# Output staging buffer and store handshake of the quantised FFN phase

A Trainium2 kernel in raw Bass, reviewed for correctness before it was run.

## The reference

~~~python
import numpy as np
import jax
import jax.numpy as jnp
def _softmax(x, axis=-1):
    return jax.nn.softmax(x, axis=axis)
def _gelu(x):
    return jax.nn.gelu(x, approximate=True)
def _silu(x):
    return jax.nn.silu(x)
def _sigmoid(x):
    return jax.nn.sigmoid(x)
def _layernorm(x, axis=-1, eps=1e-05):
    m = jnp.mean(x, axis=axis, keepdims=True)
    v = jnp.var(x, axis=axis, keepdims=True)
    return (x - m) / jnp.sqrt(v + eps)
def _scatter_add(tgt, idx, src, axis=0):
    return tgt.at[idx].add(src)
def _segment_sum(src, seg, n):
    return jax.ops.segment_sum(src, seg, n)
kernel_name = 'mk_flamingo_gated_d2_seqx_r4_1506d0'
def setup_inputs(seed: int=0):
    np.random.seed(seed)
    _w = jnp.asarray
    def _rec_inputs():
        import jax
        import jax.numpy as jnp
        _rk = jax.random.key(seed)
        x = -0.000125 + 0.9999 * jax.random.normal(jax.random.fold_in(_rk, 1), (8, 256, 1024), jnp.float32)
        _lenS = 256 - jax.random.randint(jax.random.fold_in(_rk, 7), (8,), 0, max(1, 256 // 4) + 1, jnp.int32)
        _lenS2 = 256 - jax.random.randint(jax.random.fold_in(_rk, 8), (8,), 0, max(1, 256 // 4) + 1, jnp.int32)
        _ctx_4096P = jax.random.normal(jax.random.fold_in(_rk, 11), (8, 16, 1024), jnp.float32)
        _ctx_4096c = jax.random.dirichlet(jax.random.fold_in(_rk, 511), 0.3 * jnp.ones((16,), jnp.float32), (8, 256))
        _ctx_4096t = jnp.einsum('bsk,bkd->bsd', _ctx_4096c, _ctx_4096P)
        _ctx_4096t = _ctx_4096t * jax.lax.rsqrt(jnp.mean(jnp.square(_ctx_4096t)) + 1e-12) * 0.953939
        ctx_4096 = -1.52775e-05 + 0.999936 * (_ctx_4096t + 0.3 * jax.random.normal(jax.random.fold_in(_rk, 611), (8, 256, 1024), jnp.float32))
        _g = jax.random.normal(jax.random.fold_in(_rk, 9001), (2, 2), jnp.float32)
        _g = jnp.sign(_g) * jnp.maximum(jnp.abs(_g), 1.0) + (_g == 0) * 1.0
        g_xattn = _g[0]
        g_ffn = _g[1]
        return (x, ctx_4096, g_xattn, g_ffn)
    x, ctx_4096, g_xattn, g_ffn = _rec_inputs()
    def _L0_xattn_setup():
        import jax, jax.numpy as jnp
        import numpy as np
        H = 8
        C = 2
        def _autocorrelation(Q, K, V):
            B, L, D = Q.shape
            d = D // H
            q = Q.reshape(B, L, H, d).transpose(0, 2, 1, 3)
            k = K.reshape(B, L, H, d).transpose(0, 2, 1, 3)
            v = V.reshape(B, L, H, d).transpose(0, 2, 1, 3)
            qf = jnp.fft.fft(q, axis=2)
            kf = jnp.fft.fft(k, axis=2)
            corr = jnp.fft.ifft(qf * jnp.conj(kf), axis=2).real
            topk = int(C * np.log(L))
            w, idx = jax.lax.top_k(corr.transpose(0, 1, 3, 2), topk)
            w = jax.nn.softmax(w, axis=-1)
            pos = jnp.arange(L)[:, None]
            out = jnp.zeros_like(v)
            for i in range(topk):
                g = jnp.minimum(idx[:, :, None, :, i] + pos, L - 1)
                out = out + w[:, :, None, :, i] * jnp.take_along_axis(v, g, axis=2)
            return out.transpose(0, 2, 1, 3).reshape(B, L, D)
        key = jax.random.key(seed)
        k1, k2, k3 = jax.random.split(key, 3)
        B, L, D = (16, 128, 1024)
        Q = jax.random.normal(k1, (B, L, D), dtype=jnp.float32)
        K = jax.random.normal(k2, (B, L, D), dtype=jnp.float32)
        V = jax.random.normal(k3, (B, L, D), dtype=jnp.float32)
        return {'Q': Q, 'K': K, 'V': V}
    _L0_xattn_all = _L0_xattn_setup()
    _L0_xattn_in = {k: v for k, v in _L0_xattn_all.items() if k in ()}
    del _L0_xattn_all
    def _L0_ffn_setup():
        import jax, jax.numpy as jnp
        import numpy as np
        NUM_EXPERTS = 16
        TOP_K = 2
        INTER = 112
        key = jax.random.key(seed)
        k1, k2, k3, k4, k5 = jax.random.split(key, 5)
        B, S, H = (4, 512, 1024)
        scale = 0.02
        return {'hid': jax.random.normal(k1, (B, S, H), dtype=jnp.float32), 'gate_w': jax.random.normal(k2, (NUM_EXPERTS, H), dtype=jnp.float32) * scale, 'u': jax.random.normal(k3, (NUM_EXPERTS * INTER, H), dtype=jnp.float32) * scale, 'g': jax.random.normal(k4, (NUM_EXPERTS * INTER, H), dtype=jnp.float32) * scale, 'd': jax.random.normal(k5, (H, NUM_EXPERTS * INTER), dtype=jnp.float32) * scale}
    _L0_ffn_all = _L0_ffn_setup()
    _L0_ffn_in = {k: v for k, v in _L0_ffn_all.items() if k in ('gate_w', 'u', 'g', 'd')}
    del _L0_ffn_all
    def _L1_xattn_setup():
        import jax, jax.numpy as jnp
        import numpy as np
        TEXT_DIM = 1024
        FEATURE_DIM = 1024
        def _xavier_uniform(key, shape):
            fan_in, fan_out = (shape[1], shape[0])
            limit = float(np.sqrt(6.0 / (fan_in + fan_out)))
            return jax.random.uniform(key, shape, jnp.float32, -limit, limit)
        key = jax.random.key(seed)
        k1, k2, k3, k4 = jax.random.split(key, 4)
        text = jax.random.normal(k1, (8, 512, TEXT_DIM), jnp.float32)
        features = jax.random.normal(k2, (8, 144, FEATURE_DIM), jnp.float32)
        Wq = _xavier_uniform(k3, (FEATURE_DIM, TEXT_DIM))
        bq = jnp.zeros((FEATURE_DIM,), jnp.float32)
        Wk = _xavier_uniform(k4, (FEATURE_DIM, FEATURE_DIM))
        bk = jnp.zeros((FEATURE_DIM,), jnp.float32)
        return {'text': text, 'features': features, 'Wq': Wq, 'bq': bq, 'Wk': Wk, 'bk': bk}
    _L1_xattn_all = _L1_xattn_setup()
    _L1_xattn_in = {k: v for k, v in _L1_xattn_all.items() if k in ('Wq', 'bq', 'Wk', 'bk')}
    del _L1_xattn_all
    def _L1_ffn_setup():
        import jax, jax.numpy as jnp
        import numpy as np
        H = 1024
        I = 512
        SWIGLU_LIMIT = 10.0
        QMAX = 127.0
        def _quantize_weight(w):
            s = jnp.maximum(jnp.max(jnp.abs(w), axis=1) / QMAX, 1e-08)
            q = jnp.clip(jnp.round(w / s[:, None]), -QMAX, QMAX)
            return (q.astype(jnp.float32), s.astype(jnp.float32))
        def _dynamic_quant(x, inv_smooth):
            xs = x.astype(jnp.float32) * inv_smooth
            scale = jnp.maximum(jnp.max(jnp.abs(xs), axis=-1, keepdims=True) / QMAX, 1e-08)
            q = jnp.clip(jnp.round(xs / scale), -QMAX, QMAX)
            return (q, scale)
        def _quant_gemm(q, x_scale, w_q, w_scale):
            acc = q @ w_q.T
            return acc * x_scale * w_scale[None, :]
        key = jax.random.key(seed)
        ks = jax.random.split(key, 4)
        x = jax.random.normal(ks[0], (2, 1024, H), dtype=jnp.float32)
        w_gate, s_wgate = _quantize_weight(jax.random.normal(ks[1], (I, H)) * 0.02)
        w_up, s_wup = _quantize_weight(jax.random.normal(ks[2], (I, H)) * 0.02)
        w_down, s_wdown = _quantize_weight(jax.random.normal(ks[3], (H, I)) * 0.02)
        inv_gate = jnp.ones((H,), jnp.float32)
        inv_up = jnp.ones((H,), jnp.float32)
        inv_inter = jnp.ones((I,), jnp.float32)
        return {'x': x, 'w_gate': w_gate, 's_wgate': s_wgate, 'w_up': w_up, 's_wup': s_wup, 'w_down': w_down, 's_wdown': s_wdown, 'inv_gate': inv_gate, 'inv_up': inv_up, 'inv_inter': inv_inter}
    _L1_ffn_all = _L1_ffn_setup()
    _L1_ffn_in = {k: v for k, v in _L1_ffn_all.items() if k in ('w_gate', 's_wgate', 'w_up', 's_wup', 'w_down', 's_wdown', 'inv_gate', 'inv_up', 'inv_inter')}
    del _L1_ffn_all
    return {'x': x, 'ctx_4096': ctx_4096, 'g_xattn': g_xattn, 'g_ffn': g_ffn, 'L0_ffn_gate_w': _L0_ffn_in['gate_w'], 'L0_ffn_u': _L0_ffn_in['u'], 'L0_ffn_g': _L0_ffn_in['g'], 'L0_ffn_d': _L0_ffn_in['d'], 'L1_xattn_Wq': _L1_xattn_in['Wq'], 'L1_xattn_bq': _L1_xattn_in['bq'], 'L1_xattn_Wk': _L1_xattn_in['Wk'], 'L1_xattn_bk': _L1_xattn_in['bk'], 'L1_ffn_w_gate': _L1_ffn_in['w_gate'], 'L1_ffn_s_wgate': _L1_ffn_in['s_wgate'], 'L1_ffn_w_up': _L1_ffn_in['w_up'], 'L1_ffn_s_wup': _L1_ffn_in['s_wup'], 'L1_ffn_w_down': _L1_ffn_in['w_down'], 'L1_ffn_s_wdown': _L1_ffn_in['s_wdown'], 'L1_ffn_inv_gate': _L1_ffn_in['inv_gate'], 'L1_ffn_inv_up': _L1_ffn_in['inv_up'], 'L1_ffn_inv_inter': _L1_ffn_in['inv_inter']}
def reference(x, ctx_4096, g_xattn, g_ffn, L0_ffn_gate_w, L0_ffn_u, L0_ffn_g, L0_ffn_d, L1_xattn_Wq, L1_xattn_bq, L1_xattn_Wk, L1_xattn_bk, L1_ffn_w_gate, L1_ffn_s_wgate, L1_ffn_w_up, L1_ffn_s_wup, L1_ffn_w_down, L1_ffn_s_wdown, L1_ffn_inv_gate, L1_ffn_inv_up, L1_ffn_inv_inter):
    import jax
    import jax.numpy as jnp
    def _L0_xattn_ref(Q, K, V):
        import jax, jax.numpy as jnp
        import numpy as np
        H = 8
        C = 2
        def _autocorrelation(Q, K, V):
            B, L, D = Q.shape
            d = D // H
            q = Q.reshape(B, L, H, d).transpose(0, 2, 1, 3)
            k = K.reshape(B, L, H, d).transpose(0, 2, 1, 3)
            v = V.reshape(B, L, H, d).transpose(0, 2, 1, 3)
            qf = jnp.fft.fft(q, axis=2)
            kf = jnp.fft.fft(k, axis=2)
            corr = jnp.fft.ifft(qf * jnp.conj(kf), axis=2).real
            topk = int(C * np.log(L))
            w, idx = jax.lax.top_k(corr.transpose(0, 1, 3, 2), topk)
            w = jax.nn.softmax(w, axis=-1)
            pos = jnp.arange(L)[:, None]
            out = jnp.zeros_like(v)
            for i in range(topk):
                g = jnp.minimum(idx[:, :, None, :, i] + pos, L - 1)
                out = out + w[:, :, None, :, i] * jnp.take_along_axis(v, g, axis=2)
            return out.transpose(0, 2, 1, 3).reshape(B, L, D)
        return _autocorrelation(Q, K, V)
    def _L0_ffn_ref(hid, gate_w, u, g, d):
        import jax, jax.numpy as jnp
        import numpy as np
        NUM_EXPERTS = 16
        TOP_K = 2
        INTER = 112
        B, S, H = hid.shape
        x = hid.reshape(-1, H)
        bs = x.shape[0]
        logits = x @ gate_w.T
        probs = jax.nn.softmax(logits.astype(jnp.float32), axis=-1)
        vals, idx = jax.lax.top_k(probs, TOP_K)
        vals = vals / jnp.sum(vals, axis=-1, keepdims=True)
        rows = jnp.arange(bs)[:, None]
        w = jnp.zeros((bs, NUM_EXPERTS), dtype=jnp.float32).at[rows, idx].set(vals)
        w = w.astype(x.dtype)
        gate_out = (x @ g.T).reshape(bs, NUM_EXPERTS, INTER)
        up_out = (x @ u.T).reshape(bs, NUM_EXPERTS, INTER)
        h = jax.nn.silu(gate_out) * up_out
        d_r = d.reshape(H, NUM_EXPERTS, INTER)
        out = jnp.einsum('bei,hei,be->bh', h, d_r, w)
        return out.reshape(B, S, H)
    def _L1_xattn_ref(text, features, Wq, bq, Wk, bk):
        import jax, jax.numpy as jnp
        import numpy as np
        TEXT_DIM = 1024
        FEATURE_DIM = 1024
        def _xavier_uniform(key, shape):
            fan_in, fan_out = (shape[1], shape[0])
            limit = float(np.sqrt(6.0 / (fan_in + fan_out)))
            return jax.random.uniform(key, shape, jnp.float32, -limit, limit)
        Q = jnp.einsum('btx,dx->btd', text, Wq) + bq
        K = jnp.einsum('bpx,dx->bpd', features, Wk) + bk
        scale = 1.0 / jnp.sqrt(jnp.asarray(K.shape[-1], K.dtype))
        scores = jnp.einsum('btd,bpd->btp', Q, K) * scale
        attn = jax.nn.softmax(scores, axis=-1)
        attended = jnp.einsum('btp,bpd->btd', attn, features)
        return attended
    def _L1_ffn_ref(x, w_gate, s_wgate, w_up, s_wup, w_down, s_wdown, inv_gate, inv_up, inv_inter):
        import jax, jax.numpy as jnp
        import numpy as np
        H = 1024
        I = 512
        SWIGLU_LIMIT = 10.0
        QMAX = 127.0
        def _quantize_weight(w):
            s = jnp.maximum(jnp.max(jnp.abs(w), axis=1) / QMAX, 1e-08)
            q = jnp.clip(jnp.round(w / s[:, None]), -QMAX, QMAX)
            return (q.astype(jnp.float32), s.astype(jnp.float32))
        def _dynamic_quant(x, inv_smooth):
            xs = x.astype(jnp.float32) * inv_smooth
            scale = jnp.maximum(jnp.max(jnp.abs(xs), axis=-1, keepdims=True) / QMAX, 1e-08)
            q = jnp.clip(jnp.round(xs / scale), -QMAX, QMAX)
            return (q, scale)
        def _quant_gemm(q, x_scale, w_q, w_scale):
            acc = q @ w_q.T
            return acc * x_scale * w_scale[None, :]
        orig_shape = x.shape
        x_flat = x.reshape(-1, H).astype(jnp.bfloat16)
        qg, sg = _dynamic_quant(x_flat, inv_gate)
        qu, su = _dynamic_quant(x_flat, inv_up)
        gate_out = _quant_gemm(qg, sg, w_gate, s_wgate)
        up_out = _quant_gemm(qu, su, w_up, s_wup)
        inter = jax.nn.silu(gate_out) * up_out
        inter = jnp.clip(inter, -SWIGLU_LIMIT, SWIGLU_LIMIT).astype(jnp.bfloat16)
        qi, si = _dynamic_quant(inter, inv_inter)
        out = _quant_gemm(qi, si, w_down, s_wdown)
        return out.reshape(orig_shape)
    x = x + jnp.tanh(g_xattn[0]) * _L0_xattn_ref(_layernorm(x, axis=-1), ctx_4096, ctx_4096)
    x = x + jnp.tanh(g_ffn[0]) * _L0_ffn_ref(_layernorm(x, axis=-1), L0_ffn_gate_w, L0_ffn_u, L0_ffn_g, L0_ffn_d)
    x = x + jnp.tanh(g_xattn[1]) * _L1_xattn_ref(_layernorm(x, axis=-1), ctx_4096, L1_xattn_Wq, L1_xattn_bq, L1_xattn_Wk, L1_xattn_bk)
    x = x + jnp.tanh(g_ffn[1]) * _L1_ffn_ref(_layernorm(x, axis=-1), L1_ffn_w_gate, L1_ffn_s_wgate, L1_ffn_w_up, L1_ffn_s_wup, L1_ffn_w_down, L1_ffn_s_wdown, L1_ffn_inv_gate, L1_ffn_inv_up, L1_ffn_inv_inter)
    return x
_drawn_inputs = setup_inputs
def setup_inputs(seed=0):
    import zlib
    import numpy as np
    out = dict(_drawn_inputs(seed))
    spreads = {'g_ffn': (-1.0, 0.6),
     'L1_xattn_bq': (0.0, 0.514),
     'L1_xattn_bk': (0.0, 0.8),
     'L1_ffn_inv_gate': (1.0, 0.6),
     'L1_ffn_inv_up': (1.0, 0.6),
     'L1_ffn_inv_inter': (1.0, 0.6)}
    factors = {'L0_ffn_gate_w': 2.73,
     'L1_ffn_s_wgate': 6.142,
     'L1_ffn_s_wup': 6.843,
     'L1_ffn_s_wdown': 5.833}
    for name, (base, spread) in spreads.items():
        noise = np.random.default_rng([zlib.crc32(name.encode()), seed]).standard_normal(out[name].shape)
        drawn = base * np.exp(spread * noise) if base else spread * noise
        out[name] = jnp.asarray(drawn.astype(out[name].dtype))
    for name, factor in factors.items():
        out[name] = (out[name] * factor).astype(out[name].dtype)
    return out
~~~

## The kernel before

This version failed with a semaphore race:

~~~text
SemaphoreRace: Pool (I-11318) waits for semaphore $196 qf_stored >= 16, which can be met by SP (I-9905) (incremented it to 16) and also by SP (I-9905) (incremented it to 32): on hardware the wait may pass after either.
~~~

Parts that the change does not touch are left out, as marked.

~~~python
from contextlib import ExitStack, contextmanager
import numpy as np
import concourse.bass as bass
from concourse import mybir
from concourse.alu_op_type import AluOpType as ALU
F32 = mybir.dt.float32
F32R = mybir.dt.float32r
BF16 = mybir.dt.bfloat16
I32 = mybir.dt.int32
U32 = mybir.dt.uint32
ACT = mybir.ActivationFunctionType
AX_X = mybir.AxisListType.X
P = 128
B, L, D = 8, 256, 1024
TILES = B * L // P
KD = D // P
EPS = 1e-5
TOPK = int(2 * np.log(L))
LOWEST = -3.0e38
MAGIC = 12582912.0
@contextmanager
def phase_semaphores(nc, reuse=False):
    held = []
    def take(name):
        held.append(nc.alloc_semaphore(name=name))
# ... lines 26 to 74 left out
ROWS_AT, LAST_AT, LAGS_AT, LAG_AT, POS_AT, SIGN_AT = 0, 4 * P, 7 * P, 11 * P, 11 * P + 2 * L, 19 * P + 2 * L
TABLE_COLS = SIGN_AT + P
def mirrored(x):
    return np.concatenate([x[:, :P], x[:, P:][:, ::-1]], 1)
def lag_attention(nc, x, ctx, gate, tables, Wq, Wq_home, X, scales_after, produced):
    C = 512
    with ExitStack() as ctx_:
        def sb(name, shape, dt=F32):
            return ctx_.enter_context(nc.sbuf_tensor("la_" + name, shape, dt))
# ... lines 84 to 86 left out
        bank = [ctx_.enter_context(nc.psum_tensor(f"la_bank{i}", [P, 512], F32)) for i in range(8)]
# ... lines 88 to 137 left out
        U = 2 * B
# ... lines 139 to 158 left out
        def _(sp):
            def load_x(b):
                at_least(sp, x_in, 16 * b)
                sp.dma_start(X[:, bass.ds(2 * b, 2), :], x[bass.ds(b, 1)].rearrange("o (j p) d -> p (o j) d", p=P)).then_inc(x_in, 16)
            def load_v(u, b, h):
                at_least(sp, s["spec_v2"], u - 1)
                src = ctx[bass.ds(b, 1), :, h * C:(h + 1) * C].rearrange("o (j p) c -> p (o j) c", p=P)
                sp.dma_start(v_raw[:, h, :, :], src).then_inc(v_in[h], 16)
            load_x(0)
# ... lines 168 to 174 left out
            def fill(tile):
                sp.dma_start(produced[bass.ds(tile * P, P), :], zeros[:]).then_inc(s["filled"], 16)
            sp.wait_ge(s["zeroed"], 1)
            FEWEST = 2 * B * L // P
# ... lines 179 to 254 left out
        def _(act):
# ... lines 256 to 258 left out
            def normalise(u, b, h, j):
                at_least(act, s["spec_q"], u)
                tile = 2 * b + j
                xs = X[:, bass.ds(tile, 1), halfsl(h)]
                act.wait_ge(norm.ready, b + 1)
                scale, bias = norm.scale[:, bass.ds(tile, 1)], norm.shift[:, bass.ds(tile, 1)]
                act.activation(q_n[:, j, :], xs, ACT.Identity, scale=scale, bias=bias).then_inc(s["q_ready"], 1)
            def spectra(u, odd):
                def to(kind, rows=P):
                    return vs[0:rows, bass.ds(u % 3, 1), kind, :].rearrange("p o c -> p (o c)")
                if not odd:
                    at_least(act, s["spec_v1"], u + 1)
# ... lines 271 to 326 left out
        def _(dve):
# ... lines 328 to 333 left out
            def v_spectrum(u, kind):
                return vs[:, bass.ds(u % 3, 1), kind, :].rearrange("p o c -> p (o c)")
            def c_products(u, h):
                at_least(dve, s["spec_q"], u + 1)
# ... lines 338 to 376 left out
            PER_UNIT = {"top_chain": 20, "wdone2": 4}
# ... lines 378 to 391 left out
            def add(u, b, h, j):
                at_least(dve, s["out_pe"], 2 * u + j + 1)
                xs = X[:, bass.ds(2 * b + j, 1), halfsl(h)]
                dve.scalar_tensor_tensor(out=xs, in0=bank[4 + j][:].rearrange("p (a c) -> p a c", a=1), scalar=tg[:, 0:1], in1=xs,
                                         op0=ALU.mult, op1=ALU.add).then_inc(s[f"added{j}"], 1)
            def lags(u, earlier, between):
                for name, each in PER_UNIT.items():
# ... lines 399 to 507 left out
EXPERTS, INTER = 16, 112
UP_COLS = 2 * INTER
MAX_TILES = 2 * B * L // P + EXPERTS
ROW_TILES = MAX_TILES + 4
class BatchScale:
    LINKS = 2
    STEPS = 8
    def __init__(self, nc, ctx, tag):
        def sb(name, shape):
            return ctx.enter_context(nc.sbuf_tensor(f"{tag}_{name}", shape, F32))
# ... lines 518 to 530 left out
    def on_pool(self, pool, b, n=None):
# ... lines 532 to 547 left out
        pool.tensor_tensor(self.other, self.half, self.half, ALU.mult).then_inc(self.taken, 1)
        pool.tensor_tensor(self.scale[:, bass.ds(2 * b, 2)], self.now, self.one, ALU.mult)
        pool.tensor_tensor(self.shift[:, bass.ds(2 * b, 2)], self.var, self.now, ALU.mult).then_inc(self.ready, 1)
        pool.wait_ge(self.ready, n + 1)
    def variance(self, dve, X, b, n=None):
        n = b if n is None else n
        dve.memset(self.spare, 0.0)
        for j in range(2):
            for g in range(2):
                x = X[:, bass.ds(2 * b + j, 1), g * 512:(g + 1) * 512].rearrange("p o d -> p (o d)")
                last = dve.bn_stats(self.stats[:, j, g, :], x)
        last.then_inc(self.chain, 1)
# ... lines 560 to 565 left out
EARLY = 7
SUMS_AT = 1
LIST_AT = 4
# ... lines 569 to 575 left out
def route(nc, gate_wT, X, norm, normal, listed, slots, weights, first_tile, Wk, W, M32, bk, bq,
          shift, key_bias, constant):
    with ExitStack() as ctx:
        def sb(name, shape, dt=F32):
            return ctx.enter_context(nc.sbuf_tensor("rt_" + name, shape, dt))
# ... lines 581 to 583 left out
        RING = 4
        bank = [ctx.enter_context(nc.psum_tensor(f"rt_bank{i}", [P, 512], F32)) for i in range(8)]
# ... lines 586 to 618 left out
        s = {n: sem(n) for n in names}
        stored = [sem(f"stored{i}") for i in range(RING)]
        norm.signal_with(sem)
        block = ctx.enter_context(nc.Block())
        @block.sync
        def _(sp):
# ... lines 625 to 630 left out
            for t in range(TILES):
                sp.wait_ge(s["xn_ready"], t + 1)
                sp.dma_start(normal[t * P:(t + 1) * P, :], xn[:, t % RING, :]).then_inc(stored[t % RING], 16)
                if t % 2 == 1 and t // 2 + 1 < KD:
                    load_part(t // 2 + 1)
            for i in range(RING):
                sp.wait_ge(stored[i], 16 * (TILES // RING))
        @block.gpsimd
        def _(pool):
# ... lines 640 to 654 left out
        def _(act):
            def normalise(t):
                if t >= RING:
                    act.wait_ge(s["turned"], t - RING + 1)
                    act.wait_ge(stored[t % RING], 16 * (t // RING))
                if t == TILES - 2:
                    act.wait_ge(norm.ready, 1)
# ... lines 662 to 682 left out
        def _(dve):
# ... lines 684 to 757 left out
            PAIRS = 2 * TILES
# ... lines 759 to 762 left out
            for i in range(RING):
                dve.wait_ge(stored[i], 16 * (TILES // RING))
            for g in range(2):
                some = slice(g * TILES, (g + 1) * TILES)
# ... lines 767 to 833 left out
def experts(nc, gate_up, down, normal, listed, produced, first_tile, W, M32, M, features_T, fT, fT_parts):
    with ExitStack() as ctx:
        held = ctx.enter_context(phase_semaphores(nc))
        def sb(name, shape, dt=F32):
            return ctx.enter_context(nc.sbuf_tensor("ex_" + name, shape, dt))
        def sem(name):
            return held("ex_" + name)
        bank = [ctx.enter_context(nc.psum_tensor(f"ex_bank{i}", [P, 512], F32)) for i in range(8)]
        SLOTS = 3
# ... lines 843 to 861 left out
        BESIDE = KD + 4
# ... lines 863 to 867 left out
        def _(sp):
# ... lines 869 to 877 left out
            for e in range(EXPERTS):
                lo, hi = bounds(sp, e)
                with sp.Fori(lo, hi) as g:
                    row = sp.snap(g * P)
                    sp.wait_ge(s["y_dve"], g + 2)
                    sp.dma_start(produced[bass.ds(row, P), :], y[:]).then_inc(s["y_st"], 16)
                if e + SLOTS < EXPERTS:
                    load(e + SLOTS)
            sp.wait_ge(s["all_stored"], 1)
        @block.gpsimd
        def _(pool):
# ... lines 889 to 893 left out
            def gather(g, half):
# ... lines 895 to 897 left out
                else:
                    reached = 2 * g + 1
                pool.tensor_tensor(current[:, half:half + 1], listed[:, bass.ds(g, 1)], nought[:], ALU.add).then_inc(s["current"], 1)
                pool.wait_ge(s["current"], reached)
                pool.tensor_tensor(spare[:], nought[:], nought[:], ALU.add).then_inc(s["current"], 1)
                pool.indirect_dma_start(out=xr[:, half, :], out_offset=None, in_=normal,
                                        in_offset=bass.IndirectOffsetOnAxis(ap=current[:, half:half + 1], axis=0)).then_inc(arrived[half], 16)
            def landed(g, half, n):
                pool.wait_ge(arrived[half], 16 * n)
# ... lines 907 to 956 left out
        def _(dve):
# ... lines 958 to 962 left out
            def hold(g):
                dve.wait_ge(s["rows_ready"], g + 1)
                at_least(dve, s["turned"], 2 * g)
                dve.tensor_copy(xs, xr[:, bass.ds(g % 2, 1), :].rearrange("p o d -> p (o d)")).then_inc(s["rows_held"], 1)
            dve.wait_ge(s["m_pe"], 2 * KD - EARLY)
            hold(0)
# ... lines 969 to 1028 left out
SCORE_SCALE = float(D) ** -0.5
def context_attention(nc, produced, slots, weights, ffn_gate, features, features_T, M, shift, key_bias, constant, gate, X,
                      after, ffn, xn, xT, fT, fT_parts):
    with ExitStack() as ctx:
        def sb(name, shape, dt=F32):
            return ctx.enter_context(nc.sbuf_tensor("xa_" + name, shape, dt))
# ... lines 1035 to 1039 left out
        bank = [ctx.enter_context(nc.psum_tensor(f"xa_bank{i}", [P, 512], F32)) for i in range(8)]
# ... lines 1041 to 1050 left out
        G = sb("G", [P, KD, L])
# ... lines 1052 to 1059 left out
        names = """gate_in consts one tg_done xn_ready turned xT_act xT_dve g_pe g_out s_pe maxed exped p_turned pT_out
                   out_pe added nought at combined row_gate row_pe row_hi row_lo ones fT_in fT_hi fT_lo f_in chain gains""".split()
        s = {n: sem(n) for n in names}
        arrived = [sem(f"arrived{i}") for i in range(2)]
# ... lines 1064 to 1090 left out
        def _(pool):
            pool.memset(nought, 0).then_inc(s["nought"], 1)
            pool.wait_ge(s["nought"], 1)
            def gather(b, i):
# ... lines 1095 to 1097 left out
                place = at[i if b == 0 else i % 2]
                pool.tensor_tensor(place, slots[:].rearrange("p t k -> p (t k)")[:, bass.ds(n, 1)], nought, ALU.add).then_inc(s["at"], 1)
                pool.wait_ge(s["at"], 2 * n + 1)
                pool.tensor_tensor(spare, nought, nought, ALU.add).then_inc(s["at"], 1)
                pool.indirect_dma_start(out=landing(b, i), out_offset=None, in_=produced,
                                        in_offset=bass.IndirectOffsetOnAxis(ap=place, axis=0)).then_inc(
                    arrived_first[i % 2] if b == 0 and i >= 2 else arrived[i % 2], 16)
            for i in range(4):
# ... lines 1106 to 1192 left out
        def _(dve):
# ... lines 1194 to 1197 left out
            def combine(b, i):
# ... lines 1199 to 1203 left out
                at_least(dve, s["combined"], n)
                x = X[:, bass.ds(2 * b + i // 2, 1), :].rearrange("p o d -> p (o d)")
                dve.scalar_tensor_tensor(out=x, in0=landing(b, i), scalar=row_gate[:, bass.ds(n, 1)], in1=x,
                                         op0=ALU.mult, op1=ALU.add).then_inc(s["combined"], 1)
            def features_low(b):
# ... lines 1209 to 1234 left out
            for b in range(B):
# ... lines 1236 to 1258 left out
                for i in range(4):
# ... lines 1260 to 1262 left out
                    dve.scalar_tensor_tensor(out=x, in0=bank[out_bank[i]][:], scalar=row_gain[:, j:j + 1], in1=x,
                                             op0=ALU.mult, op1=ALU.add).then_inc(s["added"], 1)
                if b + 2 < B:
                    features_low(b + 2)
                if b + 1 < B:
                    dve.wait_ge(s["added"], 4 * b + 4)
                    after.variance(dve, X, b)
        @block.tensor
        def _(pe):
            def turn(b):
                pe.wait_ge(s["row_lo"], b + 1)
                pe.wait_ge(s["consts"], 1)
                for j in range(2):
                    pe.wait_ge(s["xn_ready"], 2 * b + j + 1)
                    for k in range(KD):
                        mm = pe.transpose(bank[turned_bank[2 * j + k // 4]][:, (k % 4) * P:(k % 4 + 1) * P],
                                          xn[:, j, k * P:(k + 1) * P], ident[:])
                    mm.then_inc(s["turned"], 1)
            def row_term(b):
                at_least(pe, s["fT_lo"], 4 * b)
                for k in range(KD):
                    for part in range(2):
                        mm = pe.matmul(row_bank, key_bias[:, k, 2 * part:2 * part + 2], fT_parts[part][:, k, :],
                                       start=(k == 0 and part == 0), stop=(k == KD - 1 and part == 1))
                mm.then_inc(s["row_pe"], 1)
            def g_block(b, m):
                at_least(pe, s["g_out"], KD * b + m - 1)
                if m < 2:
                    at_least(pe, s["added"], 4 * (b - 1))
                at_least(pe, s["fT_lo"], 4 * b)
                for k in range(KD):
                    mm = split_product(pe, bank[2 + m % 2][:, 0:L], [M[part][:, k, m * P:(m + 1) * P] for part in range(2)],
                                       [fT_parts[part][:, k, :] for part in range(2)], k == 0, k == KD - 1)
                mm.then_inc(s["g_pe"], 1)
            def scores(b):
                pe.wait_ge(s["xT_act"], 2 * b + 2)
                pe.wait_ge(s["xT_dve"], 2 * b + 2)
                pe.wait_ge(s["g_out"], KD * (b + 1))
                pe.wait_ge(s["row_lo"], b + 1)
                pe.wait_ge(s["ones"], 1)
                at_least(pe, s["pT_out"], b)
                for j in range(2):
                    at_least(pe, s["added"], 4 * (b - 1) + j + 1)
                    for m in range(KD):
                        pe.matmul(bank[4 + j][:, 0:L], xT[:, m, j * P:(j + 1) * P], G[:, m, :], start=(m == 0), stop=False)
                    for part in range(2):
                        mm = pe.matmul(bank[4 + j][:, 0:L], ones[:], row[part][:], start=False, stop=(part == 1))
                mm.then_inc(s["s_pe"], 1)
            def turn_shares(b):
                pe.wait_ge(s["exped"], 2 * b + 2)
                for j in range(2):
                    for i in range(2):
                        mm = pe.transpose(bank[4][:, i * L + j * P:i * L + (j + 1) * P], prob[:, j, i * P:(i + 1) * P], ident[:])
                mm.then_inc(s["p_turned"], 1)
            def outputs(b):
                pe.wait_ge(s["pT_out"], b + 1)
                pe.wait_ge(s["f_in"], 16 * (b + 1))
                for i in range(4):
                    j, h = i // 2, i % 2
                    if i == 2 and b + 1 < B:
                        pe.wait_ge(s["g_out"], KD * (b + 2))
                    for k in range(2):
                        mm = pe.matmul(bank[out_bank[i]][:], pT[:, k, j * P:(j + 1) * P], f[:, k, h * 512:(h + 1) * 512], start=(k == 0), stop=(k == 1))
                    mm.then_inc(s["out_pe"], 1)
            row_term(0)
            for m in range(KD):
                g_block(0, m)
            turn(0)
            scores(0)
            for b in range(B):
                if b + 1 < B:
                    row_term(b + 1)
                    g_block(b + 1, 0)
                    g_block(b + 1, 1)
                turn_shares(b)
                if b + 1 < B:
                    for m in range(2, KD):
                        g_block(b + 1, m)
                    turn(b + 1)
                outputs(b)
                if b + 1 < B:
                    scores(b + 1)
HIDDEN = 512
QMAX = 127.0
SWIGLU_LIMIT = 10.0
def row(vector):
    return vector.rearrange("(a b) -> a b", a=1).partition_broadcast(P).rearrange("p a b -> p (a b)")
class Loaded:
    def __init__(self, nc, ctx, weights, smooth_rows):
        self.weights, self.smooth_rows = weights, smooth_rows
        def sb(name, shape, dt):
            return ctx.enter_context(nc.sbuf_tensor("ffn_" + name, shape, dt, side="right"))
        self.held = [sb(f"w{i}", [P, KD * HIDDEN], BF16) for i in range(2)]
        self.rows = [sb(f"row{i}", [P, D], F32) for i in range(2)]
        self.weights_in = ctx.enter_context(nc.semaphore("ffn_weights_in"))
        self.rows_in = [ctx.enter_context(nc.semaphore(f"ffn_rows_in{i}")) for i in range(2)]
def quantised_ffn(nc, ffn, w_down_T, s_gate, s_up, s_down, inv_inter, gate, X, norm, out):
    KH = HIDDEN // P
    with ExitStack() as ctx:
        def sb(name, shape, dt=F32):
            return ctx.enter_context(nc.sbuf_tensor("qf_" + name, shape, dt))
        held = ctx.enter_context(phase_semaphores(nc))
        def sem(name):
            return held("qf_" + name)
        bank = [ctx.enter_context(nc.psum_tensor(f"qf_bank{i}", [P, 512], F32)) for i in range(8)]
        w_g, w_u = ffn.held
        w_d = sb("w_d", [P, KD * HIDDEN], BF16)
        smooth = ffn.rows
        smooth_h = sb("smooth_h", [P, HIDDEN])
        scale_w = [sb("scale_wg", [P, HIDDEN]), sb("scale_wu", [P, HIDDEN])]
        scale_d = sb("scale_wd", [P, D])
        tg = sb("tg", [P, 1])
        ident = sb("ident", [P, P])
        minus_magic = sb("minus_magic", [P, 1])
        plus_magic = sb("plus_magic", [P, 1])
        xf = sb("xf", [P, 2, D], BF16)
        xs = [sb("xs_g", [P, 2, D]), sb("xs_u", [P, 2, D])]
        xq = [sb("xq_g", [P, D]), sb("xq_u", [P, D])]
        q = [sb("q_g", [P, KD, P], BF16), sb("q_u", [P, KD, P], BF16)]
        peak = sb("peak", [P, 2])
        inv_x = sb("inv_x", [P, 2, 2])
        scale_x = sb("scale_x", [P, TILES, 2])
        gated, up = (sb(n, [P, HIDDEN]) for n in ("gated", "up"))
        product, hidden_b = (sb(n, [P, HIDDEN], BF16) for n in ("product", "hidden_b"))
        hs = sb("hs", [P, HIDDEN])
        hq = sb("hq", [P, HIDDEN])
        peak_h, inv_h = (sb(n, [P, 1]) for n in ("peak_h", "inv_h"))
        spare = sb("spare", [P, 1])
        scale_h = sb("scale_h", [P, TILES])
        q_h = sb("q_h", [P, KH, P], BF16)
        y = sb("y", [P, 2, D])
        final = sb("final", [P, 2, D])
        names = """gate_in w_d_in scale_d_ready one consts tg_done xf_ready xg_ready xu_ready chain scale_ready magic_x turned_g turned_u q_ready gate_pe up_pe gated silu up hidden hidden_b hs hchain scale_h magic_h
                   turned_h qh_ready down_pe y_ready added stored""".split()
        s = {n: sem(n) for n in names}
        vec_in = [sem(f"vec_in{i}") for i in range(6)]
        norm.signal_with(sem)
        block = ctx.enter_context(nc.Block())
        def pipeline(eng, step):
            def one(t):
                step(lambda off: t + off if not isinstance(t, int) or 0 <= t + off < TILES else None)
            for t in range(-3, 3):
                one(t)
            with eng.Fori(3, TILES - 3) as t:
                one(t)
            for t in range(TILES - 3, TILES + 2):
                one(t)
        def turn_of(buffer, t):
            return tile_of(buffer, t % 2)
        def tile_of(tensor, t):
            return tensor[:, bass.ds(t, 1), :].rearrange("p o d -> p (o d)")
        @block.sync
        def _(sp):
            sp.dma_start(tg[:], column(gate, 1)).then_inc(s["gate_in"], 16)
            def load_row(i, t, v):
                sp.dma_start(t[:], row(v)).then_inc(vec_in[i], 16)
            load_row(2, scale_w[0], s_gate)
            load_row(3, scale_w[1], s_up)
            load_row(4, smooth_h, inv_inter)
            load_row(5, scale_d, s_down)
            ov = out.rearrange("b (j p) d -> (b j) p d", p=P)
            with sp.Fori(0, TILES) as t:
                sp.wait_ge(s["added"], t + 1)
                sp.dma_start(ov[bass.ds(t, 1)].rearrange("o p d -> p (o d)"), turn_of(final, t)).then_inc(s["stored"], 16)
            sp.wait_ge(s["stored"], 16 * TILES)
        @block.gpsimd
        def _(pool):
            pool.memset(minus_magic[:], -MAGIC).then_inc(s["consts"], 1)
            pool.memset(plus_magic[:], MAGIC).then_inc(s["consts"], 1)
            pool.memset(ident[:], 1.0).then_inc(s["one"], 1)
            pool.wait_ge(s["one"], 1)
            pool.affine_select(out=ident[:], in_=ident[:], compare_op=ALU.is_equal, fill=0.0, base=0,
                               pattern=[[-1, P]], channel_multiplier=1).then_inc(s["consts"], 1)
            for i in range(2):
                pool.wait_ge(ffn.rows_in[i], 16)
            def step(on):
                a, m, e = on(2), on(0), on(-2)
                if a is not None:
                    for i, ready in enumerate(("xg_ready", "xu_ready")):
                        if isinstance(a, int) and a == 0 and i == 1:
                            continue
                        pool.wait_ge(s["xf_ready"], a + 1)
                        at_least(pool, s["magic_x"], 2 * (a - 2) + i + 1)
                        if isinstance(a, int) and a == 1 and i == 1:
                            pool.wait_ge(s["xu_ready"], 1)
                        pool.tensor_tensor(turn_of(xs[i], a), turn_of(xf, a), smooth[i][:], ALU.mult).then_inc(s[ready], 1)
                if isinstance(a, int) and a == 1:
                    pool.dma_start(w_d[:].rearrange("p (k n) -> p k n", k=KH), w_down_T.rearrange("(k p) n -> p k n", p=P)).then_inc(s["w_d_in"], 16)
                    norm.prepare(pool)
                    norm.on_pool(pool, B - 1, 0)
                if e is not None:
                    pool.wait_ge(s["y_ready"], 2 * e + 2)
                    at_least(pool, s["stored"], 16 * (e - 1))
                    pool.tensor_tensor(turn_of(final, e), turn_of(y, e), tile_of(X, e), ALU.add).then_inc(s["added"], 1)
                if m is not None:
                    if isinstance(m, int) and m == 0:
                        pool.wait_ge(vec_in[4], 16)
                    pool.wait_ge(s["hidden_b"], m + 1)
                    at_least(pool, s["magic_h"], m)
                    pool.tensor_tensor(hs[:], hidden_b[:], smooth_h[:], ALU.mult).then_inc(s["hs"], 1)
            pipeline(pool, step)
        @block.scalar
        def _(act):
            def step(on):
                a, f, m, d = on(3), on(1), on(0), on(-1)
                if f is not None:
                    for i in range(2):
                        act.wait_ge(s["scale_ready"], f + 1)
                        at_least(act, s[("turned_g", "turned_u")[i]], f)
                        act.activation(xq[i][:], turn_of(xs[i], f), ACT.Identity, scale=turn_of(inv_x, f)[:, i:i + 1],
                                       bias=plus_magic[:, 0:1]).then_inc(s["magic_x"], 1)
                if d is not None:
                    act.wait_ge(s["scale_h"], d + 1)
                    at_least(act, s["turned_h"], d)
                    act.activation(hq[:], hs[:], ACT.Identity, scale=inv_h[:, 0:1], bias=plus_magic[:, 0:1]).then_inc(s["magic_h"], 1)
                if m is not None:
                    act.wait_ge(s["gated"], m + 1)
                    act.activation(bank[4][:], gated[:], ACT.Silu).then_inc(s["silu"], 1)
                if d is not None:
                    act.wait_ge(s["turned_h"], d + 1)
                    at_least(act, s["down_pe"], 2 * d)
                    act.activation(q_h[:].rearrange("p k t -> p (k t)"), bank[6][:], ACT.Identity, bias=minus_magic[:, 0:1]).then_inc(s["qh_ready"], 1)
                if f is not None:
                    for i in range(4):
                        act.wait_ge(s["turned_g"] if i < 2 else s["turned_u"], f + 1)
                        at_least(act, s["gate_pe"] if i < 2 else s["up_pe"], f)
                        act.activation(q[i // 2][:, 4 * (i % 2):4 * (i % 2) + 4, :].rearrange("p k t -> p (k t)"), bank[i][:],
                                       ACT.Identity, bias=minus_magic[:, 0:1]).then_inc(s["q_ready"], 1)
                if a is not None:
                    at_least(act, s["xg_ready"], a - 1)
                    at_least(act, s["xu_ready"], a - 1)
                    if not isinstance(a, int) or a >= TILES - 2:
                        act.wait_ge(norm.ready, 1)
                    act.activation(turn_of(xf, a), tile_of(X, a), ACT.Identity,
                                   scale=norm.scale[:, bass.ds(a, 1)], bias=norm.shift[:, bass.ds(a, 1)]).then_inc(s["xf_ready"], 1)
                if isinstance(a, int) and a == 1:
                    act.wait_ge(s["gate_in"], 16)
                    act.activation(tg[:], tg[:], ACT.Tanh).then_inc(s["tg_done"], 1)
                    act.wait_ge(s["consts"], 3)
            pipeline(act, step)
        @block.vector
        def _(dve):
            dve.wait_ge(ffn.rows_in[1], 16)
            dve.wait_ge(s["xf_ready"], 1)
            dve.tensor_tensor(turn_of(xs[1], 0), turn_of(xf, 0), smooth[1][:], ALU.mult).then_inc(s["xu_ready"], 1)
            def step(on):
                a, m, e = on(2), on(0), on(-2)
                if isinstance(a, int) and a == 1:
                    norm.variance(dve, X, B - 1, 0)
                if isinstance(m, int) and m == 0:
                    dve.wait_ge(vec_in[2], 16)
                    dve.wait_ge(vec_in[3], 16)
                if isinstance(e, int) and e == 0:
                    dve.wait_ge(vec_in[5], 16)
                    dve.wait_ge(s["tg_done"], 1)
                    dve.tensor_scalar(scale_d[:], scale_d[:], tg[:, 0:1], None, ALU.mult).then_inc(s["scale_d_ready"], 1)
                    dve.wait_ge(s["scale_d_ready"], 1)
                if e is not None:
                    for i in range(2):
                        dve.wait_ge(s["down_pe"], 2 * e + i + 1)
                        at_least(dve, s["added"], e - 1)
                        dve.scalar_tensor_tensor(out=turn_of(y, e)[:, i * 512:(i + 1) * 512], in0=bank[7 - i][:], scalar=scale_h[:, bass.ds(e, 1)],
                                                 in1=scale_d[:, i * 512:(i + 1) * 512], op0=ALU.mult, op1=ALU.mult).then_inc(s["y_ready"], 1)
                if m is not None:
                    dve.wait_ge(s["gate_pe"], m + 1)
                    dve.scalar_tensor_tensor(out=gated[:], in0=bank[4][:], scalar=scale_x[:, bass.ds(m, 1), 0],
                                             in1=scale_w[0][:], op0=ALU.mult, op1=ALU.mult).then_inc(s["gated"], 1)
                if m is not None:
                    dve.wait_ge(s["up_pe"], m + 1)
                    dve.scalar_tensor_tensor(out=up[:], in0=bank[5][:], scalar=scale_x[:, bass.ds(m, 1), 1],
                                             in1=scale_w[1][:], op0=ALU.mult, op1=ALU.mult).then_inc(s["up"], 1)
                    dve.wait_ge(s["silu"], m + 1)
                    dve.wait_ge(s["up"], m + 1)
                    dve.tensor_tensor(product[:], bank[4][:], up[:], ALU.mult).then_inc(s["hidden"], 1)
                    dve.wait_ge(s["hidden"], m + 1)
                    at_least(dve, s["hs"], m)
                    dve.tensor_scalar(hidden_b[:], product[:], SWIGLU_LIMIT, -SWIGLU_LIMIT, ALU.min, ALU.max).then_inc(s["hidden_b"], 1)
                if a is not None:
                    for i, ready in enumerate(("xg_ready", "xu_ready")):
                        dve.wait_ge(s[ready], a + 1)
                        dve.tensor_reduce(peak[:, i:i + 1], turn_of(xs[i], a), AX_X, ALU.max, apply_absolute_value=True).then_inc(s["chain"], 1)
                    dve.wait_ge(s["chain"], 3 * a + 2)
                    scale_now = scale_x[:, bass.ds(a, 1), :].rearrange("p o c -> p (o c)")
                    dve.tensor_scalar(scale_now, peak[:], 1.0 / QMAX, 1e-8, ALU.mult, ALU.max).then_inc(s["chain"], 1)
                    dve.wait_ge(s["chain"], 3 * a + 3)
                    dve.memset(spare[:], 0.0)
                    dve.reciprocal(turn_of(inv_x, a), scale_now).then_inc(s["scale_ready"], 1)
                if m is not None:
                    dve.wait_ge(s["hs"], m + 1)
                    dve.tensor_reduce(peak_h[:], hs[:], AX_X, ALU.max, apply_absolute_value=True).then_inc(s["hchain"], 1)
                    dve.wait_ge(s["hchain"], 2 * m + 1)
                    dve.tensor_scalar(scale_h[:, bass.ds(m, 1)], peak_h[:], 1.0 / QMAX, 1e-8, ALU.mult, ALU.max).then_inc(s["hchain"], 1)
                    dve.wait_ge(s["hchain"], 2 * m + 2)
                    dve.memset(spare[:], 0.0)
                    dve.reciprocal(inv_h[:], scale_h[:, bass.ds(m, 1)]).then_inc(s["scale_h"], 1)
            pipeline(dve, step)
        @block.tensor
        def _(pe):
            pe.wait_ge(s["consts"], 3)
            def step(on):
                f, m, d = on(1), on(0), on(-1)
                if isinstance(m, int) and m == 0:
                    pe.wait_ge(ffn.weights_in, 32)
                if isinstance(d, int) and d == 0:
                    pe.wait_ge(s["w_d_in"], 16)
                if m is not None:
                    for i, (w, done) in enumerate(((w_g, "gate_pe"), (w_u, "up_pe"))):
                        pe.wait_ge(s["q_ready"], 4 * m + 2 * i + 2)
                        at_least(pe, s[("hidden", "up")[i]], m)
                        for k in range(KD):
                            mm = pe.matmul(bank[4 + i][:], q[i][:, k, :], w[:, k * HIDDEN:(k + 1) * HIDDEN], start=(k == 0), stop=(k == KD - 1))
                        mm.then_inc(s[done], 1)
                if d is not None:
                    pe.wait_ge(s["magic_h"], d + 1)
                    at_least(pe, s["y_ready"], 2 * d)
                    for k in range(KH):
                        mm = pe.transpose(bank[6][:, k * P:(k + 1) * P], hq[:, k * P:(k + 1) * P], ident[:])
                    mm.then_inc(s["turned_h"], 1)
                if f is not None:
                    for i, name in enumerate("gu"):
                        pe.wait_ge(s["magic_x"], 2 * f + i + 1)
                        at_least(pe, s["q_ready"], 4 * f)
                        for k in range(KD):
                            mm = pe.transpose(bank[2 * i + k // 4][:, (k % 4) * P:(k % 4 + 1) * P], xq[i][:, k * P:(k + 1) * P], ident[:])
# ... lines 1587 to 1595 left out
OUTPUT = (B, L, D)
def build(nc, x, ctx, ctx_T, g_xattn, g_ffn, router_T, gate_up, down, Wq, bq, Wk, bk, w_gate_T, w_up_T, w_down_T,
          s_gate, s_up, s_down, inv_gate, inv_up, inv_inter, tables, out):
    normal = nc.dram_tensor("normal", (TILES * P, D), F32, kind="Internal").ap()
    produced = nc.dram_tensor("produced", (MAX_TILES * P, D), F32, kind="Internal").ap()
    with ExitStack() as stack:
        def sb(name, shape, dt=F32):
            return stack.enter_context(nc.sbuf_tensor(name, shape, dt))
# ... lines 1604 to 1606 left out
        X = sb("X", [P, TILES, D])
        running = BatchScale(nc, stack, "running_ln")
        with ExitStack() as projection:
            def with_guest(name, guest):
                at = -(-nc.sbuf_base // 32) * 32
                owner = projection.enter_context(nc.sbuf_tensor(name, [P, KD, D], F32R))
# ... lines 1613 to 1616 left out
            slots = projection.enter_context(nc.sbuf_tensor("slots", [P, TILES, 2], U32))
            weights = projection.enter_context(nc.sbuf_tensor("weights", [P, TILES, 2], F32))
            first_tile = projection.enter_context(nc.sbuf_tensor("first_tile", [P, EXPERTS + 1], I32))
            with ExitStack() as lists:
                listed = lists.enter_context(nc.sbuf_tensor("listed", [P, ROW_TILES], I32))
                at = -(-nc.sbuf_base // 32) * 32
                W = [Wq_home, lists.enter_context(nc.sbuf_tensor("Wk", [P, KD, D], F32))]
# ... lines 1624 to 1634 left out
def kernel(**inputs):
# ... lines 1636 to 1655 left out
    for name, array in laid_out.items():
        arrays["in_" + name] = np.ascontiguousarray(array)
        args.append(nc.dram_tensor("in_" + name, arrays["in_" + name].shape, mybir.dt.from_np(array.dtype), kind="ExternalInput").ap())
    args.append(nc.dram_tensor("result", OUTPUT, F32, kind="ExternalOutput").ap())
# ... lines 1660 to 1663 left out
~~~

## The change

The change removes the semaphore race on `qf_stored` with a stricter wait, and gives the last addition one staging buffer, `final`, in place of two. Pool now waits until the previous tile's store has fully landed before it writes `final` again, so at most one output DMA is in flight on `stored`. The store on the SP queue and the residual addition both address the whole `[P, D]` tile. The rest of the pipeline keeps its double buffers.

~~~diff
--- before.py
+++ after.py
@@ -1390,9 +1390,9 @@
         spare = sb("spare", [P, 1])
         scale_h = sb("scale_h", [P, TILES])
         q_h = sb("q_h", [P, KH, P], BF16)
         y = sb("y", [P, 2, D])
-        final = sb("final", [P, 2, D])
+        final = sb("final", [P, D])
         names = """gate_in w_d_in scale_d_ready one consts tg_done xf_ready xg_ready xu_ready chain scale_ready magic_x turned_g turned_u q_ready gate_pe up_pe gated silu up hidden hidden_b hs hchain scale_h magic_h
                    turned_h qh_ready down_pe y_ready added stored""".split()
         s = {n: sem(n) for n in names}
         vec_in = [sem(f"vec_in{i}") for i in range(6)]
@@ -1422,9 +1422,9 @@
             load_row(5, scale_d, s_down)
             ov = out.rearrange("b (j p) d -> (b j) p d", p=P)
             with sp.Fori(0, TILES) as t:
                 sp.wait_ge(s["added"], t + 1)
-                sp.dma_start(ov[bass.ds(t, 1)].rearrange("o p d -> p (o d)"), turn_of(final, t)).then_inc(s["stored"], 16)
+                sp.dma_start(ov[bass.ds(t, 1)].rearrange("o p d -> p (o d)"), final[:]).then_inc(s["stored"], 16)
             sp.wait_ge(s["stored"], 16 * TILES)
         @block.gpsimd
         def _(pool):
             pool.memset(minus_magic[:], -MAGIC).then_inc(s["consts"], 1)
@@ -1451,10 +1451,10 @@
                     norm.prepare(pool)
                     norm.on_pool(pool, B - 1, 0)
                 if e is not None:
                     pool.wait_ge(s["y_ready"], 2 * e + 2)
-                    at_least(pool, s["stored"], 16 * (e - 1))
-                    pool.tensor_tensor(turn_of(final, e), turn_of(y, e), tile_of(X, e), ALU.add).then_inc(s["added"], 1)
+                    at_least(pool, s["stored"], 16 * e)
+                    pool.tensor_tensor(final[:], turn_of(y, e), tile_of(X, e), ALU.add).then_inc(s["added"], 1)
                 if m is not None:
                     if isinstance(m, int) and m == 0:
                         pool.wait_ge(vec_in[4], 16)
                     pool.wait_ge(s["hidden_b"], m + 1)
~~~

## The check

The check is the build for the chip, then a run in the instruction-level simulator with its race detector on. The run must end, and the outputs must be finite and agree with the reference within bounds. The ways it can end:

A. it passes
B. a data race: two accesses to the same memory (SBUF, PSUM or DRAM) that nothing orders, a PSUM bank conflict among them
C. a semaphore race: a wait that different increments can meet, or an increment or clear that is not ordered with a wait and can change what the wait sees
D. deadlock or hang: instructions wait on each other for ever, whether the build finds the cycle, the simulator stops, or the run times out
E. NaN or inf turns up in an output or on the way
F. wrong values: finite, but they differ from the reference by more than the check allows
G. a read of memory that was never written or still holds another tile's data, or an access out of bounds
H. the build refuses the kernel: no space, an operand or instruction that the hardware rules do not allow, or a check of the builder such as low-precision accumulation
I. the chip stops the program with an error

## The review, before the run

**The semaphore `stored`, the riskiest place.** SP increments it by 16 per output DMA. Pool waits on it before each write of `final`, and SP waits on it once at the end.
- Before the change Pool waited for `16 * (e - 1)`, so stores e-2 and e-1 could both be in flight when the wait ran. The engine completions of the second could then stand in for those of the first, as the Trainium skill's page on DMA says of two DMAs sharing one semaphore.
- Now the wait is `at_least(pool, s["stored"], 16 * e)`. For e = 1 it asks for 16, and only store 0 can have been issued. Store 1 needs `sp.wait_ge(s["added"], t + 1)` with t = 1, so `added` >= 2. Pool's addition of tile 1 makes that increment, behind this very wait.
- For e = 2 it asks for 32. Store 2 needs `added` >= 3, again behind the wait. By induction at most e stores can have been issued when Pool waits for 16e, so only store e-1's last increment can meet it.
- The closing `sp.wait_ge(s["stored"], 16 * TILES)` asks for 256, the sum of all 16 stores.
- `experts` already uses one `y` buffer and one `y_st` semaphore in what looks like the same pattern.

**The buffer `final`.** Pool writes tile e, then `added` becomes e+1 and SP issues the DMA that reads it. Pool writes tile e+1 only after `stored` >= 16(e+1). Both the read after write and the write after read are ordered by full completions.

**Trip counts.** `pipeline` runs t = -3..2 unrolled, 3..12 in the loop and 13..17 unrolled. With e = t - 2, tiles 0..15 each appear once: 16 increments of `added` against 16 trips of SP. At e = 0 the wait is for 0. In the loop e >= 1, so the register form never goes below 16.

**Deadlock.** Store e-1 depends only on addition e-1, which Pool finished one step earlier. DVE's `at_least(dve, s["added"], e - 1)` protects `y`, which still has two slots, and asks for addition e-2. Pool may stall longer per tile, but no cycle forms.

**Shapes.** `final[:]` is `[P, D]`. `turn_of(y, e)`, `tile_of(X, e)` and the rearranged `ov` slice are also `[P, D]`, all fp32. No other visible use of `final` remains. SBUF use falls by 4 KiB per partition.

**Faults the earlier stop could have hidden in this phase.**
- `xf`: ACT waits for `xg_ready` and `xu_ready` >= a-1, so both products of tile a-2 are done. Safe.
- `xs`: Pool waits for `magic_x` >= 2(a-2)+i+1. That activation follows `scale_ready`, hence DVE's reductions. Safe.
- `inv_x`: DVE's write for tile a follows `xu_ready` >= a+1, which implies ACT has read tile a-2. Safe.
- `xu_ready`: DVE makes the first increment, and Pool waits for it before making the second. Safe.
- Banks 0-3: PE waits for `q_ready` >= 4f. Safe.
- Bank 4: PE, DVE, ACT and DVE are chained by `gate_pe`, `gated`, `silu` and `hidden`. Safe.
- Bank 5: `up` >= m. Safe.
- Bank 6: the transpose waits for `y_ready` >= 2d. The down product's wait is in omitted lines.
- `hs`, `inv_h`, `hq`, `q_h`: closed by `magic_h`, `hs`, `turned_h` and `down_pe`. Safe.
- The other DMA semaphores here are met by single transfers, or by a sum such as `ffn.weights_in` >= 32. No other DMA semaphore in the phase is reused per tile.

**Numerics.** The arithmetic is unchanged. Every element is still y + X in fp32.

**Least trust.** The earlier run stopped at a wait for 16, which was tile e = 2. The tail of this phase and the comparison with the reference are therefore not shown by that message, and some PE lines are omitted. The steady-state trips repeat the same proven handshakes.

Chances: A 0.88, B 0.02, C 0.04, D 0.02, E 0.005, F 0.02, G 0.005, H 0.005, I 0.005.

Forecast: A.

## The result

The version passed the check. It also gave the right result on a Trainium2 chip.

## Why

**The wait on `stored`.** The earlier try decides this. Its message names a Pool wait for `qf_stored >= 16`, which the same SP instruction could meet by raising the value to 16 or to 32. In that version the wait asked for `16 * (e - 1)`, which is 16 at e = 2.

By then Pool had finished additions 0 and 1. SP had therefore been free to issue stores 0 and 1, and nothing held store 1 back until Pool's wait had passed.

After the change Pool runs `at_least(pool, s["stored"], 16 * e)`. SP issues store t only after `sp.wait_ge(s["added"], t + 1)`. At e = 2 Pool asks for 32. Store 2 needs `added` >= 3, and the third increment comes from the addition that stands behind this wait.

So at most two stores can have been issued while Pool waits, and their sum is exactly 32. The same holds at every e from 1 on: at most e stores issued, 16e asked for. Only the last increment of store e-1 can meet the wait.

**The buffer `final`.** SP reads it in the store, and Pool writes it in `pool.tensor_tensor(final[:], turn_of(y, e), tile_of(X, e), ALU.add).then_inc(s["added"], 1)`. The read of tile e follows the write through `added`. The write of tile e+1 follows the read through `stored` >= 16(e+1). One slot is enough because the new wait already keeps at most one store in flight.

**Counts.** Pool's step uses e = t - 2. Over t = -3..17 each of the tiles 0..15 comes up once, which gives 16 increments of `added` for SP's 16 trips. The 16 stores raise `stored` to 256, the value of the closing `sp.wait_ge(s["stored"], 16 * TILES)`.

**No cycle.** In Pool's code the wait for store e-1 stands after addition e-1, which was made one step earlier. Store e-1 needs only that addition. DVE's `at_least(dve, s["added"], e - 1)` guards `y`, which keeps two slots, and asks for nothing later than addition e-2.

**Slips that would have broken it (not run).**
- One buffer with the old wait `16 * (e - 1)`: Pool could overwrite `final` while store e-1 still reads it, and the ambiguous wait would remain.
- A wait for `16 * (e + 1)`: Pool's wait stands before addition e, and SP's store e stands behind that addition, so neither could go on.
- One side left on `turn_of(final, ...)`: through `tile_of` that helper indexes its buffer with three indices, and `final` now has two dimensions.

**What the evidence does not settle.** The diff changes the buffer and the wait together, and neither was run alone. By the counts the wait alone would remove the ambiguity with two buffers kept. Two buffers with one semaphore each might also pass and keep two stores in flight. Neither variant was run. The time lost by holding each addition until the previous store has landed is not shown either.

## On a chip

A simulator pass with the race detector on does not by itself show the real timing of 16 DMA engines that finish independently and each add to the semaphore; the Trainium skill's page on DMA reports stale reads on trn2 when two DMAs in flight shared one semaphore. Here the code allows one output store in flight at a time, and the run on a Trainium2 chip gave the right result.

## The review in hindsight

The forecast of A was right. The deciding step was to count how many stores can have been issued when Pool waits: "Store 2 needs `added` >= 3, again behind the wait." That shows that the producer of the next increment is itself held by the waiter, so the value asked for equals the sum of all stores that can have been issued and leaves one way to reach it.

The review also tied the earlier message to e = 2, where `16 * (e - 1)` is 16, which fits the text of the message. It also asked what the earlier stop could have hidden and went through most of the other buffers and banks of the phase, since a run that halts at its first fault says little about later trips. The pass agrees with those checks. The review stated openly that the down product's wait was in omitted lines. Its list does not name bank 7, which DVE reads as `bank[7 - i]`, and it called the steady-state handshakes proven although the earlier run had stopped at e = 2, early in the loop.

## What to carry to other kernels

When several DMAs add to one semaphore, count how many can have been issued by the time each wait passes, leaving out any that is issued only after those the wait counts have landed, and check that the wait asks for the full sum of exactly those. Here tightening the wait from "the store before last" to "the last store" did this at the price of overlap between stores, and the buffer could then shrink to one slot. Check in the same pass that the increment waited for does not depend on an instruction behind the wait, and that the writer, the reader and the shape of the buffer were all changed together.
